# Deeper software pipelining in the attention stage, and a six-slot ring for merged rows in the merge stage

A Trainium2 kernel in raw Bass, reviewed for correctness before it was run.

## The reference

~~~python
import numpy as np
import jax
import jax.numpy as jnp
def _softmax(x, axis=-1):
    return jax.nn.softmax(x, axis=axis)
def _gelu(x):
    return jax.nn.gelu(x, approximate=True)
def _silu(x):
    return jax.nn.silu(x)
def _sigmoid(x):
    return jax.nn.sigmoid(x)
def _layernorm(x, axis=-1, eps=1e-05):
    m = jnp.mean(x, axis=axis, keepdims=True)
    v = jnp.var(x, axis=axis, keepdims=True)
    return (x - m) / jnp.sqrt(v + eps)
def _scatter_add(tgt, idx, src, axis=0):
    return tgt.at[idx].add(src)
def _segment_sum(src, seg, n):
    return jax.ops.segment_sum(src, seg, n)
kernel_name = 'mk_gnn_resnorm_d2_gnn_r32_48600b'
def setup_inputs(seed: int=0):
    np.random.seed(seed)
    _w = jnp.asarray
    def _rec_inputs():
        import jax
        import jax.numpy as jnp
        _gk = jax.random.key(seed)
        x = -0.000202 + 1 * jax.random.normal(jax.random.fold_in(_gk, 1), (50000, 128), jnp.float32)
        src = jax.random.randint(jax.random.fold_in(_gk, 2), (50000,), 0, 50000, jnp.int32)
        dst = jax.random.randint(jax.random.fold_in(_gk, 3), (50000,), 0, 50000, jnp.int32)
        _o = jnp.argsort(dst, stable=True)
        src = src[_o]
        dst = dst[_o]
        edge_type_32 = jax.random.randint(jax.random.fold_in(_gk, 14), (50000,), 0, 32, jnp.int32)
        return (x, src, dst, edge_type_32)
    x, src, dst, edge_type_32 = _rec_inputs()
    def _L0_gnn_setup():
        import jax, jax.numpy as jnp
        import numpy as np
        N = 50000
        E = 25000
        IN = 128
        OUT = 128
        H = 4
        C = OUT // H
        G = 64
        NEG_SLOPE = 0.2
        GN_EPS = 1e-05
        key = jax.random.key(seed)
        ks = jax.random.split(key, 6)
        x = jax.random.normal(ks[0], (N, IN), dtype=jnp.float32)
        edge_index = jax.random.randint(ks[1], (2, E), 0, N, dtype=jnp.int32)
        batch = jnp.sort(jax.random.randint(ks[2], (N,), 0, G, dtype=jnp.int32))
        s = float(np.sqrt(6.0 / (IN + H * C)))
        Wl = jax.random.uniform(ks[3], (IN, H * C), jnp.float32, -s, s)
        Wr = jax.random.uniform(ks[4], (IN, H * C), jnp.float32, -s, s)
        sa = float(np.sqrt(6.0 / (C + 1)))
        att = jax.random.uniform(ks[5], (H, C), jnp.float32, -sa, sa)
        bias_conv = jnp.zeros((H * C,), jnp.float32)
        gn_weight = jnp.ones((OUT,), jnp.float32)
        gn_bias = jnp.zeros((OUT,), jnp.float32)
        gn_mean_scale = jnp.ones((OUT,), jnp.float32)
        return {'x': x, 'edge_index': edge_index, 'batch': batch, 'Wl': Wl, 'Wr': Wr, 'att': att, 'bias_conv': bias_conv, 'gn_weight': gn_weight, 'gn_bias': gn_bias, 'gn_mean_scale': gn_mean_scale}
    _L0_gnn_all = _L0_gnn_setup()
    _L0_gnn_in = {k: v for k, v in _L0_gnn_all.items() if k in ('Wl', 'Wr', 'att', 'bias_conv', 'gn_weight', 'gn_bias', 'gn_mean_scale')}
    del _L0_gnn_all
    def _L1_gnn_setup():
        import jax, jax.numpy as jnp
        import numpy as np
        N_NODES = 3125
        N_EDGES = 50000
        D = 128
        N_RELS = 32
        N_BASES = 4
        N_LAYERS = 2
        key = jax.random.key(seed)
        ks = jax.random.split(key, 8)
        feat = jax.random.normal(ks[0], (N_NODES, D), dtype=jnp.float32)
        src = jax.random.randint(ks[1], (N_EDGES,), 0, N_NODES, dtype=jnp.int32)
        dst = jax.random.randint(ks[2], (N_EDGES,), 0, N_NODES, dtype=jnp.int32)
        etype = jax.random.randint(ks[3], (N_EDGES,), 0, N_RELS, dtype=jnp.int32)
        scale = 1.0 / np.sqrt(D)
        basis = jax.random.normal(ks[4], (N_LAYERS, N_BASES, D, D), dtype=jnp.float32) * scale
        comp = jax.random.normal(ks[5], (N_LAYERS, N_RELS, N_BASES), dtype=jnp.float32)
        loop_w = jax.random.normal(ks[6], (N_LAYERS, D, D), dtype=jnp.float32) * scale
        bias = jnp.zeros((N_LAYERS, D), dtype=jnp.float32)
        return {'feat': feat, 'src': src, 'dst': dst, 'etype': etype, 'basis': basis, 'comp': comp, 'loop_w': loop_w, 'bias': bias}
    _L1_gnn_all = _L1_gnn_setup()
    _L1_gnn_in = {k: v for k, v in _L1_gnn_all.items() if k in ('basis', 'comp', 'loop_w', 'bias')}
    del _L1_gnn_all
    return {'x': x, 'src': src, 'dst': dst, 'edge_type_32': edge_type_32, 'L0_gnn_Wl': _L0_gnn_in['Wl'], 'L0_gnn_Wr': _L0_gnn_in['Wr'], 'L0_gnn_att': _L0_gnn_in['att'], 'L0_gnn_bias_conv': _L0_gnn_in['bias_conv'], 'L0_gnn_gn_weight': _L0_gnn_in['gn_weight'], 'L0_gnn_gn_bias': _L0_gnn_in['gn_bias'], 'L0_gnn_gn_mean_scale': _L0_gnn_in['gn_mean_scale'], 'L1_gnn_basis': _L1_gnn_in['basis'], 'L1_gnn_comp': _L1_gnn_in['comp'], 'L1_gnn_loop_w': _L1_gnn_in['loop_w'], 'L1_gnn_bias': _L1_gnn_in['bias']}
def reference(x, src, dst, edge_type_32, L0_gnn_Wl, L0_gnn_Wr, L0_gnn_att, L0_gnn_bias_conv, L0_gnn_gn_weight, L0_gnn_gn_bias, L0_gnn_gn_mean_scale, L1_gnn_basis, L1_gnn_comp, L1_gnn_loop_w, L1_gnn_bias):
    import jax
    import jax.numpy as jnp
    def _L0_gnn_ref(x, edge_index, batch, Wl, Wr, att, bias_conv, gn_weight, gn_bias, gn_mean_scale):
        import jax, jax.numpy as jnp
        import numpy as np
        N = 50000
        E = 25000
        IN = 128
        OUT = 128
        H = 4
        C = OUT // H
        G = 64
        NEG_SLOPE = 0.2
        GN_EPS = 1e-05
        n = x.shape[0]
        loop = jnp.arange(n, dtype=edge_index.dtype)
        src = jnp.concatenate([edge_index[0], loop])
        dst = jnp.concatenate([edge_index[1], loop])
        xl = (x @ Wl).reshape(n, H, C)
        xr = (x @ Wr).reshape(n, H, C)
        m = xl[src] + xr[dst]
        e = jax.nn.leaky_relu(m, NEG_SLOPE)
        logits = jnp.einsum('ehc,hc->eh', e, att)
        amax = jax.ops.segment_max(logits, dst, num_segments=n)
        ex = jnp.exp(logits - amax[dst])
        denom = jax.ops.segment_sum(ex, dst, num_segments=n)
        alpha = ex / (denom[dst] + 1e-16)
        out = jax.ops.segment_sum(alpha[:, :, None] * xl[src], dst, num_segments=n)
        out = out.reshape(n, H * C) + bias_conv
        ones = jnp.ones((n, 1), out.dtype)
        cnt = jnp.maximum(jax.ops.segment_sum(ones, batch, num_segments=G), 1.0)
        mean = jax.ops.segment_sum(out, batch, num_segments=G) / cnt
        out_c = out - mean[batch] * gn_mean_scale
        var = jax.ops.segment_sum(out_c * out_c, batch, num_segments=G) / cnt
        y = out_c / jnp.sqrt(var[batch] + GN_EPS) * gn_weight + gn_bias
        return jax.nn.elu(y)
    def _L1_gnn_ref(feat, src, dst, etype, basis, comp, loop_w, bias):
        import jax, jax.numpy as jnp
        import numpy as np
        N_NODES = 3125
        N_EDGES = 50000
        D = 128
        N_RELS = 32
        N_BASES = 4
        N_LAYERS = 2
        n_nodes = feat.shape[0]
        n_layers, n_bases = (basis.shape[0], basis.shape[1])
        h = feat
        for l in range(n_layers):
            h_src = h[src]
            c = comp[l][etype]
            msg = c[:, 0:1] * (h_src @ basis[l, 0])
            for b in range(1, n_bases):
                msg = msg + c[:, b:b + 1] * (h_src @ basis[l, b])
            agg = jax.ops.segment_sum(msg, dst, num_segments=n_nodes)
            h = jnp.tanh(agg + h @ loop_w[l] + bias[l])
        return h
    edge_index = jnp.stack([src, dst])
    batch0 = jnp.zeros((50000,), jnp.int32)
    x = _layernorm(x + _L0_gnn_ref(x, edge_index, batch0, L0_gnn_Wl, L0_gnn_Wr, L0_gnn_att, L0_gnn_bias_conv, L0_gnn_gn_weight, L0_gnn_gn_bias, L0_gnn_gn_mean_scale), axis=-1)
    x = _layernorm(x + _L1_gnn_ref(x, src, dst, edge_type_32, L1_gnn_basis, L1_gnn_comp, L1_gnn_loop_w, L1_gnn_bias), axis=-1)
    return x
_drawn_inputs = setup_inputs
def setup_inputs(seed=0):
    import zlib
    import numpy as np
    out = dict(_drawn_inputs(seed))
    spreads = {'L0_gnn_bias_conv': (0.0, 0.51),
     'L0_gnn_gn_weight': (1.0, 0.2),
     'L0_gnn_gn_bias': (0.0, 0.1),
     'L0_gnn_gn_mean_scale': (1.0, 0.6),
     'L1_gnn_bias': (0.0, 0.1)}
    factors = {}
    for name, (base, spread) in spreads.items():
        noise = np.random.default_rng([zlib.crc32(name.encode()), seed]).standard_normal(out[name].shape)
        drawn = base * np.exp(spread * noise) if base else spread * noise
        out[name] = jnp.asarray(drawn.astype(out[name].dtype))
    for name, factor in factors.items():
        out[name] = (out[name] * factor).astype(out[name].dtype)
    return out
~~~

## The kernel before

This version passed the check below.

Parts that the change does not touch are left out, as marked.

~~~python
from contextlib import ExitStack
import concourse.bass as bass
from concourse import mybir
F32 = mybir.dt.float32
I32 = mybir.dt.int32
ALU = mybir.AluOpType
ACT = mybir.ActivationFunctionType
AX = mybir.AxisListType
P = 128
D = 128
H = 4
C = D // H
BASES = 4
RELS = 32
LAYERS = 2
N = 50000
E = 50000
NT = 13
GROUP = NT * P
NG = N // GROUP
TAIL = N - NG * GROUP
LAST = NG // 2
NODE_TILES = NG * NT + 1
ET = 392
EG = 7
EGROUPS = ET // EG
EITER = EGROUPS // 2
FULL_E = (P - 1) * ET
REST_E = E - FULL_E
EPAD = P * ET
FAR = 65536
PAD_DST = 65535
LOW = 1e30
SLOPE = 0.2
EPS = 1e-5
def chunks(tiles):
    return [(c, t, min(4, tiles - t)) for c, t in enumerate(range(0, tiles, 4))]
def after(eng, sem, count):
    if not isinstance(count, int) or count > 0:
        eng.wait_ge(sem, count)
CHAINS = 4
ROWS = 100
TE = 125
TILES_E = CHAINS * ROWS
GAP = 256
SLOTS = TE + 1
WIDE = D + 2 * H + 1
WIDTHS = (WIDE, D, D)
W_ROWS = N + CHAINS * GAP + P
RING = 6
YBANKS = (1, 2, 3, 4, 7)
QUADS = NODE_TILES // 4 + 1
# ... lines 53 to 101 left out
def gnn_kernel(nc, x, src, dst, etype, Wl, Wr, att, bias_conv, gn_weight, gn_bias, gn_mean_scale,
               basis, comp, loop_w, bias, out):
    ctx = ExitStack()
    with ctx:
        def sb(name, shape, dt=F32):
            return ctx.enter_context(nc.sbuf_tensor(name, shape, dt))
        def sem(name):
            return ctx.enter_context(nc.semaphore(name))
        def sems(name):
            return [sem(f"{name}{k}") for k in range(2)]
        xl_d = nc.dram_tensor("xl_d", [N, D], F32).ap()
        conv_d = nc.dram_tensor("conv_d", [N, D], F32).ap()
        x1_d = nc.dram_tensor("x1_d", [N, D], F32).ap()
        w_d = [nc.dram_tensor(f"w{l}_d", [W_ROWS, WIDTHS[l]], F32).ap() for l in range(LAYERS + 1)]
        rowt_d = nc.dram_tensor("rowt_d", [TILES_E + 1, P], F32).ap()
        dlast_d = nc.dram_tensor("dlast_d", [TILES_E], F32).ap()
        drop_d = nc.dram_tensor("drop_d", [ROWS, CHAINS, H, P], F32).ap()
        h1_d = nc.dram_tensor("h1_d", [N, D], F32).ap()
        pad_d = nc.dram_tensor("pad_d", [EPAD], I32).ap()
        sorted_d = [nc.dram_tensor(f"sorted_{n}_d", [E, 1], I32).ap() for n in ("src", "dst", "etype")]
# ... lines 122 to 205 left out
        psum = [ctx.enter_context(nc.psum_tensor(f"bank{k}", [P, 512], F32)) for k in range(8)]
# ... lines 207 to 233 left out
        ag_cp, ag_arg, ag_exp, cv_ok, cv_sq, cv_mm = (
            sem("ag_cp"), sem("ag_arg"), sem("ag_exp"), sem("cv_ok"), sem("cv_sq"), sem("cv_mm"))
        zeroed, gn_var, gn_std, gn_ok = sem("zeroed"), sem("gn_var"), sem("gn_std"), sem("gn_ok")
        nx_in, nx_used, nx_ok, nx_out = sems("nx_in"), sems("nx_used"), sems("nx_ok"), sems("nx_out")
# ... lines 238 to 245 left out
        r = ({n: sem(f"r_{n}") for n in (
            "t_ps", "t_cp", "y_ps", "first", "y_used", "s_ok", "carry", "c_ps", "c_cp",
            "zero_ok", "zero_out", "bridge_in", "bridge_ok", "bridge_out",
            "nt_ps", "nt_cp", "sel_ok", "m_ps", "z_ok", "th_ok", "u_ok", "var_ok", "norm_ok", "nh_ok")}
            | {n: [sem(f"r_{n}{k}") for k in range(3)] for n in ("h_in", "nh_out")}
            | {n: [sem(f"r_{n}{k}") for k in range(RING)] for n in ("n_in", "nw_in")}
            | {"w_out": [sem(f"r_w_out{c}") for c in range(CHAINS)]})
        def counts_before(l):
# ... lines 254 to 261 left out
            lists_with_first = {
                "n_in": [16 * len(range(k, QUADS, RING)) + 16 * (k == last % RING) for k in range(RING)],
                "nw_in": [64 * len(range(k, QUADS, RING)) - 16 * (k == last % RING) for k in range(RING)],
                "nh_out": [16 * len(range(k, QUADS, 3)) + 16 * (k == last % 3) for k in range(3)]}
            return ({n: l * v for n, v in per.items()} | {n: (l + 1) * v for n, v in with_first.items()}
                    | {n: [l * v for v in vs] for n, vs in lists.items()}
                    | {n: [(l + 1) * v for v in vs] for n, vs in lists_with_first.items()})
# ... lines 269 to 273 left out
        def if_unsorted(eng):
            eng.wait_ge(order_known, 1)
            return eng.If(eng.value_load(unsorted_i[0:1, 0:1]) > 0)
        block = ctx.enter_context(nc.Block())
        tile_node, fresh, rank = (tile_f[:, k, :, :] for k in range(3))
# ... lines 279 to 282 left out
        slot_tables = (slot_src, slot_dst, slot_row, slot_open, slot_node, slot_etype, slot_last)
        def of_row(table, i):
            return table[:, :].rearrange("p (c i) -> p c i", c=CHAINS)[:, :, i:i + 1]
        def quad(k, s, width=D):
            return work[k][:, s * 4 * width:(s + 1) * 4 * width].rearrange("p (t d) -> p t d", d=width)
        def packed(q, width):
            return quad((5, 0)[q % RING // 3], q % 3, width)
        def h_rows(q):
            return quad((6, 1)[q % RING // 3], q % 3)
        def x_rows(q):
            return quad((11, 2)[q % RING // 3], q % 3)
        def addresses(eng, row, least=0):
            return nc.values_load_multi_w_load_instructions(
                row, engines=[eng.engine], min_val=least, max_val=N + CHAINS * GAP,
                skip_runtime_bounds_check_because="a rank is below the number of edges, plus a gap for each chain")[1]
        def load_packed(eng, l, q, first, last):
            last = min(last, quad_tiles(q))
            if first < last:
                for t, at in zip(range(first, last), addresses(eng, node_at[q:q + 1, first:last])):
# ... lines 302 to 305 left out
        def wait_rows(eng, l, q):
            before = counts_before(l)["n_in"][q % RING]
            eng.wait_ge(r["n_in"][q % RING], before + (32 if l == 1 else 16) * (q // RING + (2 if q == QUADS - 1 else 1)))
        def node_quad(dram, q, tile, load):
            pairs = []
            whole = min(4, (N - 4 * q * P) // P)
            if whole:
                pairs.append((tile[:, 0:whole, :], dram[4 * q * P:(4 * q + whole) * P, :].rearrange("(t p) d -> p t d", p=P)))
            if whole < quad_tiles(q):
                pairs.append((tile[0:TAIL, whole, :], dram[N - TAIL:N, :]))
            return [(a, b) if load else (b, a) for a, b in pairs]
        edge_rows = lambda a, o=0: a[o:o + FULL_E].rearrange("(p t) -> p t", t=ET)
        @block.sync
        def _(sp):
            def load_tables(src_a, dst_a, etype_a, into):
                for k, a in enumerate((src_a, dst_a, etype_a)):
                    sp.dma_start(raw[:, k, :, :], a.rearrange("(c i p) -> i c p", c=CHAINS, p=TE)).then_inc(into, 16)
                sp.dma_start(before_i[1:ROWS, 0:1], dst_a[TE - 1:TE - 1 + (ROWS - 1) * TE]
# ... lines 324 to 383 left out
            def load_own(q):
                if q >= 3:
                    sp.wait_ge(qt_ps, q - 2)
                for to, part in node_quad(x, q, quad(9, q % 3), True):
                    sp.dma_start(to, part).then_inc(q_in[q % 3], 16)
            def save_xl(q):
                sp.wait_ge(ql_cp, q + 1)
                for to, part in node_quad(xl_d, q, quad(11, q % 3), False):
                    sp.dma_start(to, part).then_inc(xl_out[q % 3], 16)
            def save_sums(i):
                sp.wait_ge(ec_cp, i + 1)
                for c, at in enumerate(addresses(sp, edge_at[i:i + 1, :])):
                    if i:
                        sp.wait_ge(ew_out[c], 16 * i)
# ... lines 398 to 403 left out
            sp.dma_start(rowt_d[0:TILES_E, :].rearrange("(c i) w -> i c w", c=CHAINS), rowt[:, :, :]).then_inc(rowt_out, 16)
            sp.dma_start(rowt_d[TILES_E:TILES_E + 1, :], far_row[:, :]).then_inc(rowt_out, 16)
            sp.wait_ge(dlast_out, 16)
            sp.dma_start(dlast_b[:, :], dlast_d.partition_broadcast(P)).then_inc(dlast_in, 16)
            for i in range(ROWS + 3):
                if i + 2 < ROWS:
                    load_drop(i + 2)
                if i + 2 < QUADS:
                    load_own(i + 2)
                if 1 <= i <= QUADS:
                    save_xl(i - 1)
                if i >= 3:
                    save_sums(i - 3)
            for c in range(CHAINS):
                sp.wait_ge(ew_out[c], 16 * ROWS)
            for k in range(3):
                sp.wait_ge(xl_out[k], counts_before(0)["nh_out"][k])
            sp.wait_ge(zero_ok, 1)
            at = addresses(sp, end_at[0:1, 0:1])[0]
            sp.dma_start(w_d[0][bass.ds(at, P), :], work[6][:, 0:WIDE]).then_inc(zero_out, 16)
            sp.wait_ge(zero_out, 16)
            for k, c in enumerate(range(CHAINS - 1, 0, -1)):
                head = work[5][:, 0:WIDE]
                at = addresses(sp, edge_at[0:1, c:c + 1], GAP)[0]
# ... lines 428 to 432 left out
            def load_merge(q):
# ... lines 434 to 436 left out
                load_packed(sp, -1, q, 0, 3)
                for to, part in node_quad(xl_d, q, h_rows(q), True):
                    sp.dma_start(to, part).then_inc(r["n_in"][q % RING], 16)
            for q in range(QUADS):
                load_merge(q)
            end_stage(sp, 2)
            def load_nx(i, s, rows, tiles):
                after(sp, nx_used[s], i)
                load(conv_d, 0, nx_in, i, s, rows, tiles)
                load(x, 2, nx_in, i, s, rows, tiles)
            def save_nx(i, s, rows, tiles):
# ... lines 448 to 452 left out
            for l in range(LAYERS):
                was, width = counts_before(l), D
                for i in range(ROWS):
                    sp.wait_ge(r["c_cp"], was["c_cp"] + i + 1)
                    for c, at in enumerate(addresses(sp, edge_at[i:i + 1, :])):
                        if i:
                            sp.wait_ge(r["w_out"][c], was["w_out"][c] + 16 * i)
# ... lines 460 to 465 left out
                sp.wait_ge(r["zero_out"], was["zero_out"] + 16)
                for k, c in enumerate(range(CHAINS - 1, 0, -1)):
                    head = work[5][:, 0:width]
                    at = addresses(sp, edge_at[0:1, c:c + 1], GAP)[0]
# ... lines 470 to 474 left out
                def load_group(q):
# ... lines 476 to 478 left out
                    for to, part in node_quad((x1_d, h1_d)[l], q, h_rows(q), True):
                        sp.dma_start(to, part).then_inc(r["n_in"][q % RING], 16)
                    if l:
                        if q >= RING:
                            sp.wait_ge(r["u_ok"], was["u_ok"] + q - RING + 1)
                        for to, part in node_quad(x1_d, q, x_rows(q), True):
                            sp.dma_start(to, part).then_inc(r["n_in"][q % RING], 16)
                for q in range(RING - 2):
                    load_group(q)
# ... lines 488 to 492 left out
        def _(pool):
# ... lines 494 to 514 left out
            def column(s, k, t):
                return bass.IndirectOffsetOnAxis(ap=idx_st[:, s, k, t:t + 1], axis=0)
            pool.wait_ge(order_seen, 1)
            pool.partition_all_reduce(unsorted[:, 1:2], unsorted[:, 0:1], P, bass.bass_isa.ReduceOp.max).then_inc(order_all, 1)
            with if_unsorted(pool):
                pool.wait_ge(places_ok, 1)
                pool.wait_ge(branch_in, 16 * 6)
                for k, (table, dram) in enumerate(zip((src_i, dst_i, etype_i), sorted_d)):
                    def move(g):
                        after(pool, moved, 16 * (k * ET + g * EG))
                        at = bass.ds(g * EG, EG)
                        pool.tensor_copy(idx_st[:, 0, 0, :], xr_idx[:, at])
# ... lines 527 to 529 left out
                        for t in range(EG):
                            pool.indirect_dma_start(dram, column(0, 0, t), idx_st[:, 0, 1, t:t + 1], None,
                                                    bounds_check=E - 1, oob_is_err=False).then_inc(moved, 16)
                    in_pairs(pool, move, EGROUPS)
                pool.wait_ge(moved, 16 * 3 * ET)
# ... lines 535 to 542 left out
                                                bass.IndirectOffsetOnAxis(ap=table[:, a:a + 1], axis=0)).then_inc(e_in[i % 3], 16)
            pool.wait_ge(tile_ok, 1)
            pool.wait_ge(rowt_out, 32)
            for g in range(4):
                pool.indirect_dma_start(node_row[:, g, :], None, rowt_d,
                                        bass.IndirectOffsetOnAxis(ap=tile_at[:, g:g + 1], axis=0)).then_inc(tile_in, 16)
            end_stage(pool, 1)
            for q in range(QUADS):
                pool.wait_ge(cv_ok, q + 1)
                for to, part in node_quad(conv_d, q, quad(10, q % 3), False):
                    pool.dma_start(to, part).then_inc(r["nh_out"][q % 3], 16)
            for k in range(3):
                pool.wait_ge(r["nh_out"][k], counts_before(0)["nh_out"][k])
            end_stage(pool, 2)
            def inverse_row_deviation(i, s, rows, tiles):
                pool.wait_ge(nx_v, 2 * i + s + 1)
                after(pool, nx_ok[s], i)
                pool.tensor_tensor(affine[0:rows, s, 0, 0:tiles], rstd[0:rows, 0, 0:tiles], neg_half[0:rows, 0:tiles],
                                   ALU.pow).then_inc(nx_r, 1)
            node_groups(pool, inverse_row_deviation)
            end_stage(pool, 3)
            for l in range(LAYERS):
# ... lines 565 to 582 left out
                def save_group(q):
                    pool.wait_ge(r["nh_ok"], was["nh_ok"] + q + 1)
                    for to, part in node_quad((h1_d, out)[l], q, quad(10, q % 3), False):
                        pool.dma_start(to, part).then_inc(r["nh_out"][q % 3], 16)
                lag = (0, 2)[l]
                for q in range(QUADS + lag):
# ... lines 589 to 592 left out
                for k in range(3):
                    pool.wait_ge(r["nh_out"][k], counts_before(l + 1)["nh_out"][k])
                end_stage(pool, 5 + 2 * l)
        @block.tensor
        def _(pe):
            pe.wait_ge(consts, 11)
            pe.wait_ge(weights_in, 16 * 10)
            A, B, LEFT, BOTH, SMALL, HOT = (psum[k] for k in (0, 1, 2, 3, 4, 7))
# ... lines 601 to 610 left out
                for c in range(CHAINS):
                    last = pe.transpose(psum[1 + k][:, c * ROWS:(c + 1) * ROWS], slots[:, k, c, :], ident[0:ROWS, 0:ROWS])
                last.then_inc(slot_ps, 1)
            pe.wait_ge(pos_ok, 1)
            pe.wait_ge(slot_cp, 5)
            pe.wait_ge(comp_in, 16 * CHAINS * LAYERS)
            def turn_edges(i):
                pe.wait_ge(e_in[i % 3], 128 * (i // 3 + 1))
                if i:
                    pe.wait_ge(qt_cp, min(i, QUADS))
                    pe.wait_ge(xd_cp, i)
                for c in range(CHAINS):
                    pe.transpose(A[:, c * P:(c + 1) * P], quad(0, i % 3)[:, c, :], ident[:, :])
                for c in range(CHAINS):
                    last = pe.transpose(B[:, c * P:(c + 1) * P], quad(1, i % 3)[:, c, :], ident[:, :])
                last.then_inc(tx_ps, 1)
            def project_edges(i):
                pe.wait_ge(xs_cp, i + 1)
                pe.wait_ge(xd_cp, i + 1)
                if i:
                    pe.wait_ge(ql_cp, min(i, QUADS))
                    pe.wait_ge(qm_cp, min(i, QUADS))
                for c in range(CHAINS):
                    at = slice(c * P, (c + 1) * P)
                    xs, xd = quad(5, i % 2)[:, c, :], quad(6, i % 2)[:, c, :]
                    pe.matmul(LEFT[:, at], xs, w_lr[:, 0:D], start=True, stop=True)
                    pe.matmul(BOTH[:, at], xs, w_lr[:, 0:D], start=True, stop=False)
                    last = pe.matmul(BOTH[:, at], xd, w_lr[:, D:2 * D], start=False, stop=True)
                last.then_inc(pj_ps, 1)
            def turn_own(q):
                pe.wait_ge(q_in[q % 3], 16 * (q // 3 + 1) + (16 if q == QUADS - 1 else 0))
                pe.wait_ge(xs_cp, q + 1)
                for t in range(4):
                    last = pe.transpose(A[:, t * P:(t + 1) * P], quad(9, q % 3)[:, t, :], ident[:, :])
                last.then_inc(qt_ps, 1)
            def project_own(q):
                pe.wait_ge(qt_cp, q + 1)
                pe.wait_ge(l_cp, q + 1)
                pe.wait_ge(m_cp, q + 1)
                for t in range(4):
                    at = slice(t * P, (t + 1) * P)
                    pe.matmul(LEFT[:, at], quad(10, q % 2)[:, t, :], w_lr[:, 0:D], start=True, stop=True)
                    last = pe.matmul(BOTH[:, at], quad(10, q % 2)[:, t, :], w_sum[:, :], start=True, stop=True)
                last.then_inc(qp_ps, 1)
            def turn_logits(i):
                pe.wait_ge(lg_ok, i + 1)
                if i:
                    pe.wait_ge(ex_ok, i)
                pe.transpose(SMALL[0:CHAINS * H, 0:P], logit[:, i % 2, :], ident[:, :]).then_inc(tg_ps, 1)
            def turn_back(i):
                pe.wait_ge(arg_ok, i + 1)
                n = CHAINS * H
# ... lines 663 to 680 left out
                    for k in range(4):
                        last = pe.transpose(HOT[:, k * P:(k + 1) * P], hot[n % 2][:, k * P:(k + 1) * P], ident[:, :])
                    last.then_inc(hot_ps, 1)
                if i % 4 == 2:
                    pe.wait_ge(hot_cp, n + 1)
                    for k in range(4):
                        last = pe.matmul(HOT[:, k * 32:(k + 1) * 32], hot_t[n % 2][:, k * P:(k + 1) * P],
                                         comp_x[:, :, :, :].rearrange("q l c b -> q (l c b)"), start=True, stop=True)
                    last.then_inc(coef_ps, 1)
            for i in range(ROWS + 2):
                if 1 <= i <= ROWS:
                    turn_logits(i - 1)
                if i < ROWS:
                    turn_edges(i)
                    project_edges(i)
                if 1 <= i <= ROWS:
                    turn_back(i - 1)
                if i < QUADS:
                    turn_own(i)
                if i >= 2:
                    compact(i - 2)
                if i < QUADS:
                    project_own(i)
                if i < ROWS:
                    weigh(i)
            end_stage(pe, 1)
            pe.wait_ge(zeroed, 1)
            for b in range(2):
                pe.matmul(psum[b][:, :], ones[:, :], work[12][:, 0:512], start=True, stop=False, skip_group_check=True)
            def gather_sums(q):
                pe.wait_ge(r["sel_ok"], q + 1)
                wait_packed(pe, -1, q)
                if q >= 2:
                    pe.wait_ge(ag_cp, q - 1)
                for t in range(quad_tiles(q)):
                    o = t % 2 * (D + 2 * H)
                    last = pe.matmul(psum[2 + 2 * (q % 2) + t // 2][:, o:o + D + 2 * H], quad(8, q % 3)[:, t, :],
                                     packed(q, WIDE)[:, t, 0:D + 2 * H], start=True, stop=True)
                last.then_inc(r["m_ps"], 1)
            def sums(q):
                pe.wait_ge(cv_sq, q + 1)
                n = quad_tiles(q)
                whole = n if tile_rows(4 * q + n - 1) == P else n - 1
                for b, rows in enumerate((quad(10, q % 3), quad(4, q % 2))):
                    last = pe.matmul(psum[b][:, 0:whole * D], ones[:, :], rows[:, 0:whole, :].rearrange("p t d -> p (t d)"),
                                     start=False, stop=False, skip_group_check=True)
                    if whole < n:
                        last = pe.matmul(psum[b][:, whole * D:n * D], ones[0:TAIL, :], rows[0:TAIL, whole, :],
                                         start=False, stop=False, skip_group_check=True)
                last.then_inc(cv_mm, 1)
            for u in range(QUADS // 2 + 1):
                if 2 * u < QUADS:
                    gather_sums(2 * u)
                    gather_sums(2 * u + 1)
                if u:
                    sums(2 * u - 2)
                    sums(2 * u - 1)
            end_stage(pe, 2)
            end_stage(pe, 3)
            for l in range(LAYERS):
                was, width = counts_before(l), D
                per_bank = 4
                def turn(i):
                    pe.wait_ge(r["h_in"][i % 3], was["h_in"][i % 3] + 64 * (i // 3 + 1))
                    if i:
                        pe.wait_ge(r["t_cp"], was["t_cp"] + i)
# ... lines 747 to 781 left out
                def turn_nodes(q):
# ... lines 783 to 785 left out
                    for t in range(quad_tiles(q)):
                        rows = tile_rows(4 * q + t)
                        last = pe.transpose(psum[q % 2][:, t * P:t * P + rows], h_rows(q)[0:rows, t, :], ident[0:rows, 0:rows])
                    last.then_inc(r["nt_ps"], 1)
                def update(q):
# ... lines 791 to 809 left out
        def _(act):
            st = Steps(act, act_steps)
            A, B, LEFT, BOTH, SMALL, HOT = (psum[k] for k in (0, 1, 2, 3, 4, 7))
            for k in range(7):
                act.wait_ge(idx_ps if k < 2 else slot_ps, k + 1 if k < 2 else k - 1)
                act.activation(slot_tables[k][:, :], psum[1 + k][:, 0:TILES_E], ACT.Copy).then_inc(idx_cp if k < 2 else slot_cp, 1)
            def flat(k, s):
                return work[k][:, s * 512:(s + 1) * 512]
            def edges_turned(i):
                act.wait_ge(tx_ps, i + 1)
                if i >= 2:
                    act.wait_ge(pj_ps, i - 1)
                act.activation(flat(5, i % 2), A[:, :], ACT.Copy).then_inc(xs_cp, 1)
                act.activation(flat(6, i % 2), B[:, :], ACT.Copy).then_inc(xd_cp, 1)
            def edges_projected(i):
                act.wait_ge(pj_ps, i + 1)
                if i >= 3:
                    act.wait_ge(v_ok, i - 2)
                act.activation(flat(7, i % 3), LEFT[:, :], ACT.Copy).then_inc(l_cp, 1)
                if i >= 2:
                    act.wait_ge(lg_ok, i - 1)
                act.activation(flat(8, i % 2), BOTH[:, :], ACT.Copy).then_inc(m_cp, 1)
            def own_turned(q):
                act.wait_ge(qt_ps, q + 1)
                if q >= 2:
                    act.wait_ge(qp_ps, q - 1)
                act.activation(flat(10, q % 2), A[:, :], ACT.Copy).then_inc(qt_cp, 1)
            def own_projected(q):
                act.wait_ge(qp_ps, q + 1)
                after(act, xl_out[q % 3], 16 * (q // 3))
                act.activation(flat(11, q % 3), LEFT[:, :], ACT.Copy).then_inc(ql_cp, 1)
                if q >= 2:
                    act.wait_ge(ql_ok, q - 1)
                act.activation(flat(12, q % 2), BOTH[:, :], ACT.Copy).then_inc(qm_cp, 1)
            def logits_turned(i):
                act.wait_ge(tg_ps, i + 1)
                if i >= 2:
                    act.wait_ge(arg_ok, i - 1)
                act.activation(logit_t[:, i % 2, :], SMALL[0:CHAINS * H, 0:P], ACT.Copy).then_inc(tg_cp, 1)
            def gains(i):
                act.wait_ge(tb_ps, i + 1)
                if i >= 2:
# ... lines 852 to 866 left out
                if i % 4 == 1:
                    act.wait_ge(hot_ps, n + 1)
                    if n >= 2:
                        act.wait_ge(coef_ps, n - 1)
                    act.activation(hot_t[n % 2], HOT[:, :], ACT.Copy).then_inc(hot_cp, 1)
                if i % 4 == 2:
                    act.wait_ge(coef_ps, n + 1)
                    act.activation(coef[:, 4 * n:4 * n + 4, :, :, :].rearrange("p i l c b -> p (i l c b)"),
                                   HOT[:, 0:128], ACT.Copy).then_inc(coef_cp, 1)
            for i in range(ROWS + 2):
                if 1 <= i <= ROWS:
                    logits_turned(i - 1)
                if i < ROWS:
                    edges_turned(i)
                    edges_projected(i)
                if 1 <= i <= ROWS:
                    gains(i - 1)
                if i < QUADS:
                    own_turned(i)
                if i >= 2:
                    compacted(i - 2)
                if i < QUADS:
                    own_projected(i)
                if i < ROWS:
                    weigh(i)
            for k in range(CHAINS - 1):
                act.wait_ge(join_arg, k + 1)
                act.activation(join[:, 4:6, :], join[:, 2:4, :], ACT.Exp).then_inc(join_exp, 1)
            end_stage(act, 1)
            def agg_of(q):
                return work[2 + q // 2 % 2][:, q % 2 * 4 * (D + 2 * H):(q % 2 + 1) * 4 * (D + 2 * H)].rearrange(
                    "p (t d) -> p t d", d=D + 2 * H)
            def aggregated(q):
# ... lines 900 to 903 left out
                for b in range(2):
                    m = min(2, n - 2 * b)
                    last = act.activation(agg_of(q)[:, 2 * b:2 * b + m, :],
                                          psum[2 + 2 * (q % 2) + b][:, 0:m * (D + 2 * H)].rearrange("p (t d) -> p t d", d=D + 2 * H),
                                          ACT.Copy)
                last.then_inc(ag_cp, 1)
            def share_exps(u):
                act.wait_ge(ag_arg, u + 1)
                act.activation(shares[:, u % 2, :, :, :], parts[:, u % 2, :, :, :], ACT.Exp).then_inc(ag_exp, 1)
            def squares(q):
                n = quad_tiles(q)
                act.wait_ge(cv_ok, q + 1)
                if q >= 2:
                    act.wait_ge(cv_mm, q - 1)
                act.activation(quad(4, q % 2)[:, 0:n, :], quad(10, q % 3)[:, 0:n, :], ACT.Square).then_inc(cv_sq, 1)
            def last_load(q):
                if q < QUADS:
                    if q >= RING:
                        act.wait_ge(r["m_ps"], q - RING + 1)
                    load_packed(act, -1, q, 3, 4)
            for q in range(4):
                last_load(q)
            for u in range(QUADS // 2 + 1):
                if 2 * u < QUADS:
                    aggregated(2 * u)
                    last_load(2 * u + 4)
                    aggregated(2 * u + 1)
                    last_load(2 * u + 5)
                    share_exps(u)
                if u:
                    squares(2 * u - 2)
                    squares(2 * u - 1)
            act.wait_ge(gn_var, 1)
            act.activation(stat[:, 5, :], stat[:, 4, :], ACT.Sqrt).then_inc(gn_std, 1)
            end_stage(act, 2)
            def elu_part(i, s, rows, tiles):
                act.wait_ge(nx_y, 2 * i + s + 1)
                w = tiles * D
                st.did(act.activation(work[8][0:rows, 0:w], work[6][0:rows, 0:w], ACT.Relu, scale=-1.0))
                st.wait()
                act.activation(work[7][0:rows, 0:w], work[8][0:rows, 0:w], ACT.Exp, scale=-1.0).then_inc(nx_e, 1)
            def elu_step(group, following):
# ... lines 946 to 948 left out
                act.wait_ge(nx_n, 2 * i + s + 1)
                after(act, nx_out[s], 16 * i)
                for t in range(tiles):
                    ins = act.activation(tiles_of(4 + s)[0:rows, t, :], tiles_of(9 + s)[0:rows, t, :], ACT.Identity,
# ... lines 953 to 1042 left out
        def _(dve):
# ... lines 1044 to 1179 left out
            dve.wait_ge(slot_cp, 5)
            def flat(k, s):
                return work[k][:, s * 512:(s + 1) * 512]
            def by_head(a):
                return a.rearrange("p t (h c) -> p t h c", h=H)
            def attend(m, m_quad, to, ok):
                st.did(dve.scalar_tensor_tensor(m, m, SLOPE, m, ALU.mult, ALU.max))
                st.wait()
                st.did(dve.tensor_tensor(m_quad, m_quad, over_tiles(att_b[:, :], P, 4), ALU.mult))
                st.wait()
                dve.tensor_reduce(to, by_head(m_quad), AX.X, ALU.add).then_inc(ok, 1)
            def slot_matrix(i):
                if i >= 3:
# ... lines 1193 to 1197 left out
            def maxima(i):
# ... lines 1199 to 1203 left out
                if i >= 2:
                    dve.wait_ge(tb_ps, i - 1)
                for to in (run_max[:, 0:1], lg[:, 0:1]):
                    st.did(dve.tensor_copy(to, carried) if i else dve.memset(to, 0.0))
                st.did(dve.tensor_tensor_scan(run_max[:, 1:SLOTS], gap[:, 1:SLOTS], lg[:, 1:SLOTS], carried if i else 0.0,
                                              ALU.add, ALU.max))
# ... lines 1210 to 1238 left out
                for k in range(4):
                    last = dve.tensor_tensor(hot[n % 2][:, k * P:(k + 1) * P].rearrange("p (c r) -> p c r", c=CHAINS),
                                             of_row(slot_etype, i + k).to_broadcast([P, CHAINS, RELS]),
                                             rel_id[:, :].unsqueeze(1).to_broadcast([P, CHAINS, RELS]), ALU.is_equal)
                last.then_inc(hot_ok, 1)
            for i in range(ROWS + 1):
                if i:
                    slot_matrix(i - 1)
                    maxima(i - 1)
                if i < ROWS:
                    dve.wait_ge(m_cp, i + 1)
                    if i >= 2:
                        dve.wait_ge(tg_ps, i - 1)
                    attend(flat(8, i % 2), quad(8, i % 2), logit[:, i % 2, :].rearrange("p (t h) -> p t h", h=H), lg_ok)
                if i:
                    values(i - 1)
                if i < QUADS:
                    dve.wait_ge(qm_cp, i + 1)
                    attend(flat(12, i % 2), quad(12, i % 2), self_logit[:, 4 * i:4 * i + 4, :], ql_ok)
                if i % 4 == 0 and i < ROWS:
                    hot_types(i)
            dve.wait_ge(ec_cp, ROWS)
            dve.memset(work[6][:, 0:WIDE], 0.0).then_inc(zero_ok, 1)
            for k, c in enumerate(range(CHAINS - 1, 0, -1)):
                head = work[5][0:1, 0:WIDE].rearrange("p (t d) -> p t d", t=1)
                kept = quad(3, (ROWS - 1) % 3, WIDE)[0:1, c - 1:c, :]
                cont = shared[0:1, c:c + 1]
                of_head = lambda a: a.unsqueeze(1)
# ... lines 1267 to 1308 left out
            for c in range(1, CHAINS):
                to = node_f if c < CHAINS - 1 else node_at[:, :]
                st.did(dve.tensor_tensor(to, node_f, regions[:, c - 1, :], ALU.add))
                st.wait()
            end_stage(dve, 1)
# ... lines 1314 to 1326 left out
            def pair_of(u):
                return work[2 + u % 2][:, 0:8 * (D + 2 * H)].rearrange("p (t d) -> p t d", d=D + 2 * H)
            def share_args(u):
                agg, own = pair_of(u), self_logit[:, 8 * u:8 * u + 8, :]
# ... lines 1331 to 1342 left out
            def merged(u):
# ... lines 1344 to 1349 left out
                st.did(dve.scalar_tensor_tensor(den.rearrange("p t h -> p (t h)"), den.rearrange("p t h -> p (t h)"), 1e-16,
                                                own.rearrange("p t h -> p (t h)"), ALU.add, ALU.add))
                st.wait()
                st.did(dve.reciprocal(inv, den))
                st.wait()
                st.did(dve.tensor_tensor(edge, edge, inv, ALU.mult))
                st.did(dve.tensor_tensor(own, own, inv, ALU.mult))
                for q in (2 * u, 2 * u + 1):
                    n, at = quad_tiles(q), slice(4 * (q % 2), 4 * (q % 2) + quad_tiles(q))
                    conv, xl = quad(10, q % 3)[:, 0:n, :], h_rows(q)[:, 0:n, :]
                    wait_rows(dve, -1, q)
                    after(dve, r["nh_out"][q % 3], 16 * (q // 3))
                    if q >= 3:
                        dve.wait_ge(cv_mm, q - 2)
                    st.wait()
                    st.did(dve.tensor_tensor(by_head(conv), by_head(agg[:, at, 0:D]), per_head(edge[:, at, :]), ALU.mult))
                    st.did(dve.tensor_tensor(by_head(xl), by_head(xl), per_head(own[:, at, :]), ALU.mult))
                    st.wait()
                    dve.tensor_tensor(conv, conv, xl, ALU.add).then_inc(cv_ok, 1)
            node_matrix(-1, 0)
            node_matrix(-1, 1)
            for u in range(QUADS // 2 + 1):
                if 2 * u + 2 < QUADS:
# ... lines 1373 to 1377 left out
                if u:
                    merged(u - 1)
            dve.wait_ge(cv_mm, QUADS)
            for b in range(2):
                st.did(dve.tensor_reduce(stat[:, b, :], psum[b][:, :].rearrange("p (k d) -> p d k", d=D), AX.X, ALU.add))
# ... lines 1383 to 1534 left out
_INS = ['x', 'src', 'dst', 'edge_type_32', 'L0_gnn_Wl', 'L0_gnn_Wr', 'L0_gnn_att', 'L0_gnn_bias_conv',
        'L0_gnn_gn_weight', 'L0_gnn_gn_bias', 'L0_gnn_gn_mean_scale', 'L1_gnn_basis', 'L1_gnn_comp',
        'L1_gnn_loop_w', 'L1_gnn_bias']
def kernel(**inputs):
# ... lines 1539 to 1544 left out
    for name in _INS:
        a = _np.ascontiguousarray(inputs[name])
        arrays[f"in_{name}_dram"] = a
        args.append(nc.dram_tensor(f"in_{name}_dram", a.shape, _mybir.dt.from_np(a.dtype), kind="ExternalInput").ap())
    args.append(nc.dram_tensor("out_0_dram", (N, D), _mybir.dt.float32, kind="ExternalOutput").ap())
# ... lines 1550 to 1553 left out
~~~

## The change

The change loosens two pipelined stages so that engines wait less on each other. In the attention stage, edge transposes run one trip ahead, the projection and save of the nodes' own rows trail by one trip and their logits by two, with wait counts shifted to match. In the merge stage, merged rows move from three slots of `work[10]` to six slots over `work[10]` and `work[7]`. Squares get three slots, and the squares and column sums lag the merge by one more pair.

~~~diff
--- before.py
+++ after.py
@@ -288,8 +288,10 @@
         def packed(q, width):
             return quad((5, 0)[q % RING // 3], q % 3, width)
         def h_rows(q):
             return quad((6, 1)[q % RING // 3], q % 3)
+        def merged_rows(q):
+            return quad((10, 7)[q % RING // 3], q % 3)
         def x_rows(q):
             return quad((11, 2)[q % RING // 3], q % 3)
         def addresses(eng, row, least=0):
             return nc.values_load_multi_w_load_instructions(
@@ -409,10 +411,10 @@
                 if i + 2 < ROWS:
                     load_drop(i + 2)
                 if i + 2 < QUADS:
                     load_own(i + 2)
-                if 1 <= i <= QUADS:
-                    save_xl(i - 1)
+                if 2 <= i <= QUADS + 1:
+                    save_xl(i - 2)
                 if i >= 3:
                     save_sums(i - 3)
             for c in range(CHAINS):
                 sp.wait_ge(ew_out[c], 16 * ROWS)
@@ -548,9 +550,9 @@
                                         bass.IndirectOffsetOnAxis(ap=tile_at[:, g:g + 1], axis=0)).then_inc(tile_in, 16)
             end_stage(pool, 1)
             for q in range(QUADS):
                 pool.wait_ge(cv_ok, q + 1)
-                for to, part in node_quad(conv_d, q, quad(10, q % 3), False):
+                for to, part in node_quad(conv_d, q, merged_rows(q), False):
                     pool.dma_start(to, part).then_inc(r["nh_out"][q % 3], 16)
             for k in range(3):
                 pool.wait_ge(r["nh_out"][k], counts_before(0)["nh_out"][k])
             end_stage(pool, 2)
@@ -616,21 +618,22 @@
             pe.wait_ge(comp_in, 16 * CHAINS * LAYERS)
             def turn_edges(i):
                 pe.wait_ge(e_in[i % 3], 128 * (i // 3 + 1))
                 if i:
-                    pe.wait_ge(qt_cp, min(i, QUADS))
                     pe.wait_ge(xd_cp, i)
+                if i >= 2:
+                    pe.wait_ge(qt_cp, min(i - 1, QUADS))
                 for c in range(CHAINS):
                     pe.transpose(A[:, c * P:(c + 1) * P], quad(0, i % 3)[:, c, :], ident[:, :])
                 for c in range(CHAINS):
                     last = pe.transpose(B[:, c * P:(c + 1) * P], quad(1, i % 3)[:, c, :], ident[:, :])
                 last.then_inc(tx_ps, 1)
             def project_edges(i):
                 pe.wait_ge(xs_cp, i + 1)
                 pe.wait_ge(xd_cp, i + 1)
-                if i:
-                    pe.wait_ge(ql_cp, min(i, QUADS))
-                    pe.wait_ge(qm_cp, min(i, QUADS))
+                if i >= 2:
+                    pe.wait_ge(ql_cp, min(i - 1, QUADS))
+                    pe.wait_ge(qm_cp, min(i - 1, QUADS))
                 for c in range(CHAINS):
                     at = slice(c * P, (c + 1) * P)
                     xs, xd = quad(5, i % 2)[:, c, :], quad(6, i % 2)[:, c, :]
                     pe.matmul(LEFT[:, at], xs, w_lr[:, 0:D], start=True, stop=True)
@@ -638,16 +641,16 @@
                     last = pe.matmul(BOTH[:, at], xd, w_lr[:, D:2 * D], start=False, stop=True)
                 last.then_inc(pj_ps, 1)
             def turn_own(q):
                 pe.wait_ge(q_in[q % 3], 16 * (q // 3 + 1) + (16 if q == QUADS - 1 else 0))
-                pe.wait_ge(xs_cp, q + 1)
+                pe.wait_ge(xs_cp, q + 2)
                 for t in range(4):
                     last = pe.transpose(A[:, t * P:(t + 1) * P], quad(9, q % 3)[:, t, :], ident[:, :])
                 last.then_inc(qt_ps, 1)
             def project_own(q):
                 pe.wait_ge(qt_cp, q + 1)
-                pe.wait_ge(l_cp, q + 1)
-                pe.wait_ge(m_cp, q + 1)
+                pe.wait_ge(l_cp, q + 2)
+                pe.wait_ge(m_cp, q + 2)
                 for t in range(4):
                     at = slice(t * P, (t + 1) * P)
                     pe.matmul(LEFT[:, at], quad(10, q % 2)[:, t, :], w_lr[:, 0:D], start=True, stop=True)
                     last = pe.matmul(BOTH[:, at], quad(10, q % 2)[:, t, :], w_sum[:, :], start=True, stop=True)
@@ -686,22 +689,24 @@
                     for k in range(4):
                         last = pe.matmul(HOT[:, k * 32:(k + 1) * 32], hot_t[n % 2][:, k * P:(k + 1) * P],
                                          comp_x[:, :, :, :].rearrange("q l c b -> q (l c b)"), start=True, stop=True)
                     last.then_inc(coef_ps, 1)
+            turn_edges(0)
             for i in range(ROWS + 2):
+                if i + 1 < ROWS:
+                    turn_edges(i + 1)
                 if 1 <= i <= ROWS:
                     turn_logits(i - 1)
                 if i < ROWS:
-                    turn_edges(i)
                     project_edges(i)
-                if 1 <= i <= ROWS:
-                    turn_back(i - 1)
                 if i < QUADS:
                     turn_own(i)
                 if i >= 2:
                     compact(i - 2)
-                if i < QUADS:
-                    project_own(i)
+                if 1 <= i <= ROWS:
+                    turn_back(i - 1)
+                if 1 <= i <= QUADS:
+                    project_own(i - 1)
                 if i < ROWS:
                     weigh(i)
             end_stage(pe, 1)
             pe.wait_ge(zeroed, 1)
@@ -720,22 +725,22 @@
             def sums(q):
                 pe.wait_ge(cv_sq, q + 1)
                 n = quad_tiles(q)
                 whole = n if tile_rows(4 * q + n - 1) == P else n - 1
-                for b, rows in enumerate((quad(10, q % 3), quad(4, q % 2))):
+                for b, rows in enumerate((merged_rows(q), quad(4, q % 3))):
                     last = pe.matmul(psum[b][:, 0:whole * D], ones[:, :], rows[:, 0:whole, :].rearrange("p t d -> p (t d)"),
                                      start=False, stop=False, skip_group_check=True)
                     if whole < n:
                         last = pe.matmul(psum[b][:, whole * D:n * D], ones[0:TAIL, :], rows[0:TAIL, whole, :],
                                          start=False, stop=False, skip_group_check=True)
                 last.then_inc(cv_mm, 1)
-            for u in range(QUADS // 2 + 1):
+            for u in range(QUADS // 2 + 2):
                 if 2 * u < QUADS:
                     gather_sums(2 * u)
                     gather_sums(2 * u + 1)
-                if u:
-                    sums(2 * u - 2)
-                    sums(2 * u - 1)
+                if u >= 2:
+                    sums(2 * u - 4)
+                    sums(2 * u - 3)
             end_stage(pe, 2)
             end_stage(pe, 3)
             for l in range(LAYERS):
                 was, width = counts_before(l), D
@@ -872,22 +877,24 @@
                 if i % 4 == 2:
                     act.wait_ge(coef_ps, n + 1)
                     act.activation(coef[:, 4 * n:4 * n + 4, :, :, :].rearrange("p i l c b -> p (i l c b)"),
                                    HOT[:, 0:128], ACT.Copy).then_inc(coef_cp, 1)
+            edges_turned(0)
             for i in range(ROWS + 2):
+                if i + 1 < ROWS:
+                    edges_turned(i + 1)
                 if 1 <= i <= ROWS:
                     logits_turned(i - 1)
                 if i < ROWS:
-                    edges_turned(i)
                     edges_projected(i)
-                if 1 <= i <= ROWS:
-                    gains(i - 1)
                 if i < QUADS:
                     own_turned(i)
                 if i >= 2:
                     compacted(i - 2)
-                if i < QUADS:
-                    own_projected(i)
+                if 1 <= i <= ROWS:
+                    gains(i - 1)
+                if 1 <= i <= QUADS:
+                    own_projected(i - 1)
                 if i < ROWS:
                     weigh(i)
             for k in range(CHAINS - 1):
                 act.wait_ge(join_arg, k + 1)
@@ -912,28 +919,29 @@
                 act.activation(shares[:, u % 2, :, :, :], parts[:, u % 2, :, :, :], ACT.Exp).then_inc(ag_exp, 1)
             def squares(q):
                 n = quad_tiles(q)
                 act.wait_ge(cv_ok, q + 1)
-                if q >= 2:
-                    act.wait_ge(cv_mm, q - 1)
-                act.activation(quad(4, q % 2)[:, 0:n, :], quad(10, q % 3)[:, 0:n, :], ACT.Square).then_inc(cv_sq, 1)
+                if q >= 3:
+                    act.wait_ge(cv_mm, q - 2)
+                act.activation(quad(4, q % 3)[:, 0:n, :], merged_rows(q)[:, 0:n, :], ACT.Square).then_inc(cv_sq, 1)
             def last_load(q):
                 if q < QUADS:
                     if q >= RING:
                         act.wait_ge(r["m_ps"], q - RING + 1)
                     load_packed(act, -1, q, 3, 4)
             for q in range(4):
                 last_load(q)
-            for u in range(QUADS // 2 + 1):
+            for u in range(QUADS // 2 + 2):
                 if 2 * u < QUADS:
                     aggregated(2 * u)
                     last_load(2 * u + 4)
                     aggregated(2 * u + 1)
                     last_load(2 * u + 5)
+                if u >= 2:
+                    squares(2 * u - 4)
+                    squares(2 * u - 3)
+                if 2 * u < QUADS:
                     share_exps(u)
-                if u:
-                    squares(2 * u - 2)
-                    squares(2 * u - 1)
             act.wait_ge(gn_var, 1)
             act.activation(stat[:, 5, :], stat[:, 4, :], ACT.Sqrt).then_inc(gn_std, 1)
             end_stage(act, 2)
             def elu_part(i, s, rows, tiles):
@@ -1244,18 +1252,19 @@
             for i in range(ROWS + 1):
                 if i:
                     slot_matrix(i - 1)
                     maxima(i - 1)
+                if 2 <= i <= QUADS + 1:
+                    q = i - 2
+                    dve.wait_ge(qm_cp, q + 1)
+                    attend(flat(12, q % 2), quad(12, q % 2), self_logit[:, 4 * q:4 * q + 4, :], ql_ok)
                 if i < ROWS:
                     dve.wait_ge(m_cp, i + 1)
                     if i >= 2:
                         dve.wait_ge(tg_ps, i - 1)
                     attend(flat(8, i % 2), quad(8, i % 2), logit[:, i % 2, :].rearrange("p (t h) -> p t h", h=H), lg_ok)
                 if i:
                     values(i - 1)
-                if i < QUADS:
-                    dve.wait_ge(qm_cp, i + 1)
-                    attend(flat(12, i % 2), quad(12, i % 2), self_logit[:, 4 * i:4 * i + 4, :], ql_ok)
                 if i % 4 == 0 and i < ROWS:
                     hot_types(i)
             dve.wait_ge(ec_cp, ROWS)
             dve.memset(work[6][:, 0:WIDE], 0.0).then_inc(zero_ok, 1)
@@ -1355,13 +1364,13 @@
                 st.did(dve.tensor_tensor(edge, edge, inv, ALU.mult))
                 st.did(dve.tensor_tensor(own, own, inv, ALU.mult))
                 for q in (2 * u, 2 * u + 1):
                     n, at = quad_tiles(q), slice(4 * (q % 2), 4 * (q % 2) + quad_tiles(q))
-                    conv, xl = quad(10, q % 3)[:, 0:n, :], h_rows(q)[:, 0:n, :]
+                    conv, xl = merged_rows(q)[:, 0:n, :], h_rows(q)[:, 0:n, :]
                     wait_rows(dve, -1, q)
-                    after(dve, r["nh_out"][q % 3], 16 * (q // 3))
-                    if q >= 3:
-                        dve.wait_ge(cv_mm, q - 2)
+                    after(dve, r["nh_out"][q % 3], 16 * (q // 3 - 1))
+                    if q >= RING:
+                        dve.wait_ge(cv_mm, q - RING + 1)
                     st.wait()
                     st.did(dve.tensor_tensor(by_head(conv), by_head(agg[:, at, 0:D]), per_head(edge[:, at, :]), ALU.mult))
                     st.did(dve.tensor_tensor(by_head(xl), by_head(xl), per_head(own[:, at, :]), ALU.mult))
                     st.wait()
~~~

## The check

The check is the build for the chip, then a run in the instruction-level simulator with its race detector on. The run must end, and the outputs must be finite and agree with the reference within bounds. The ways it can end:

A. it passes
B. a data race: two accesses to the same memory (SBUF, PSUM or DRAM) that nothing orders, a PSUM bank conflict among them
C. a semaphore race: a wait that different increments can meet, or an increment or clear that is not ordered with a wait and can change what the wait sees
D. deadlock or hang: instructions wait on each other for ever, whether the build finds the cycle, the simulator stops, or the run times out
E. NaN or inf turns up in an output or on the way
F. wrong values: finite, but they differ from the reference by more than the check allows
G. a read of memory that was never written or still holds another tile's data, or an access out of bounds
H. the build refuses the kernel: no space, an operand or instruction that the hardware rules do not allow, or a check of the builder such as low-precision accumulation
I. the chip stops the program with an error

## The review, before the run

Constants: N = 50000 gives QUADS = 98. Quad 97 has two whole tiles and a tail of 80 rows. ROWS = 100 and RING = 6.

**Attention stage, bank A.** PE order is now te(0), te(1), to(0), te(2), to(1), and so on. `turn_edges(i)` waits for `xd_cp >= i` and, from i = 2, for `qt_cp >= i-1`. These cover the reads of te(i-1) and to(i-2). `turn_own(q)` waits for `xs_cp >= q+2`, the copy of te(q+1). For q = 97 that is 99 of 100. Safe.

**LEFT and BOTH.** The order is pe(0), pe(1), po(0), pe(2), po(1). From i = 2, `ql_cp` and `qm_cp >= i-1` cover po(i-2), and on ACT that copy follows edges_projected(i-1). pe(1) has no direct wait for the copies of pe(0). However, `turn_edges(2)` runs before it on PE and waits for `qt_cp >= 1`. On ACT, own_turned(0) follows edges_projected(0). Safe. `project_own(q)` waits for `l_cp` and `m_cp >= q+2`, which matches.

**work[5], [6], [10], [11], [12].** `pj_ps >= i-1`, `qp_ps >= q-1`, `xl_out` and `ql_ok >= q-1` still name the previous reader of each slot. `save_xl(i-2)` runs to i = 99 and the own attend on DVE also to i = 99, so all 98 quads are covered.

**Deadlock, attention.** In trip i, `compact(i-2)` appears to need only values(i-2) from DVE trip i-1. `turn_back(i-1)` needs maxima(i-1), which needs the logits copied early in ACT trip i. `po(i-1)` needs edges_projected(i), earlier in the same ACT trip. No cycle was found; the bodies of `compact` and `gains` are not shown.

**Deadlock, merge.** PE and ACT now run u to 50, so sums(96) and sums(97) are issued and `cv_mm >= QUADS` is met. squares(2u-3) needs sums(2u-6), from PE trip u-1. merged(u-1) needs at most sums(2u-7), from PE trip u-2. No cycle.

**Merge buffers.** `quad(4, q % 3)` is guarded by `cv_mm >= q-2`. In `merged_rows(q)` the PE and ACT readers of quad q-6 are covered by `cv_mm >= q - RING + 1`. `work[7]` shows no other user in this stage, though some lines are hidden.

**Least trusted: `nh_out` in the merge.** The third reader of a merged slot is Pool's store to `conv_d`. There are now six slots, but that store still increments `r["nh_out"][q % 3]`, one of three semaphores. DVE guards reuse with `after(dve, r["nh_out"][q % 3], 16 * (q // 3 - 1))`.

Take q = 6. The wait is `nh_out[0] >= 16`, meant for the store of quad 0. Pool issues the store of quad 3 once `cv_ok >= 4`, without waiting for the store of quad 0. DVE's write of quad 3 had no `nh_out` wait either, since 16*(1-1) = 0. So both stores can be in flight, each adding up to 16 to `nh_out[0]`. Some increments of quad 3 with some of quad 0 can reach 16 while quad 0 is still being read.

The Trainium skill (DMA: Bandwidth & Descriptors) says a completion count is the sum of separately finishing engines. It asks for one semaphore per in-flight slot.

The old wait, `16 * (q // 3)`, demanded everything issued so far on that semaphore, so only one store could be outstanding. Other rings keep that discipline: `n_in` and `nw_in` have RING semaphores, and `ew_out[c]` stores are serialised by SP. Here nothing orders quad 3's increments after the wait. `cv_mm` says nothing about the store.

The final totals on `nh_out` are still right, so the stage would end. The arithmetic is also unchanged, so wrong values are unlikely in simulator order. The race detector should object to the wait first. It would pass only if stores from one queue count as completing in order.

Chances: A 0.21, B 0.09, C 0.62, D 0.03, E 0.01, F 0.02, G 0.01, H 0.01, I 0.00.

Forecast: C

## The result

The version failed with a semaphore race.

~~~text
SemaphoreRace: DVE (I-57162) waits for semaphore $235 r_nh_out0 >= 16, which can be met by Pool (I-21272) (incremented it to 16) and also by Pool (I-21278) (incremented it to 32): on hardware the wait may pass after either.
~~~

## The repair

A later version passed the same check. Against the failing version:

~~~diff
--- before.py
+++ after.py
@@ -544,18 +544,19 @@
                         pool.indirect_dma_start(quad(k, i % 3)[:, c, :], None, x,
                                                 bass.IndirectOffsetOnAxis(ap=table[:, a:a + 1], axis=0)).then_inc(e_in[i % 3], 16)
             pool.wait_ge(tile_ok, 1)
             pool.wait_ge(rowt_out, 32)
             for g in range(4):
                 pool.indirect_dma_start(node_row[:, g, :], None, rowt_d,
                                         bass.IndirectOffsetOnAxis(ap=tile_at[:, g:g + 1], axis=0)).then_inc(tile_in, 16)
             end_stage(pool, 1)
             for q in range(QUADS):
+                after(pool, r["nh_out"][q % 3], 16 * (q // 3))
                 pool.wait_ge(cv_ok, q + 1)
                 for to, part in node_quad(conv_d, q, merged_rows(q), False):
                     pool.dma_start(to, part).then_inc(r["nh_out"][q % 3], 16)
             for k in range(3):
                 pool.wait_ge(r["nh_out"][k], counts_before(0)["nh_out"][k])
             end_stage(pool, 2)
             def inverse_row_deviation(i, s, rows, tiles):
                 pool.wait_ge(nx_v, 2 * i + s + 1)
                 after(pool, nx_ok[s], i)
~~~

## Why

The change gave merged rows six slots but left their stores on three semaphores. `merged_rows(q)` uses `work[10]` for quads 0 to 2 of each six and `work[7]` for quads 3 to 5. Quad 6 is therefore the first to return to the slot of quad 0. Pool's store of quad q still increments `r["nh_out"][q % 3]`, so quads 0, 3 and 6 share `r_nh_out0`.

DVE guards reuse with `after(dve, r["nh_out"][q % 3], 16 * (q // 3 - 1))`. On `r_nh_out0` the threshold is 16 only when q // 3 = 2 and q % 3 = 0, so the wait in the message is that of q = 6. It is meant to say that the store of quad 0 has finished reading `work[10]`.

The increments to 16 and to 32 are the first two on that semaphore, from the stores of quads 0 and 3. The instruction numbers agree. Each early Pool trip emits one wait and one store, so three trips are six instructions, and I-21272 and I-21278 are six apart.

Nothing orders those two stores. Pool issues the second after `pool.wait_ge(cv_ok, q + 1)`, which says only that DVE has written the quads up to 3. For q = 3, DVE's own threshold is 16 * (1 - 1) = 0, and `after` emits no wait for that. Both stores can be in flight, so either can carry the count across 16.

Before the change DVE waited for `16 * (q // 3)`. At q = 3 that was 16, so DVE wrote quad 3 only once the store of quad 0 had landed, and `cv_ok` passed that order on to Pool. The old wait protected the slot and also kept the stores of one semaphore apart. Lowering it by 16 kept the first property in intent and dropped the second. The same holds on `r_nh_out1` and `r_nh_out2`, and at later trips; the tool reports one case.

The repair adds one line in the Pool loop: `after(pool, r["nh_out"][q % 3], 16 * (q // 3))`, ahead of the `cv_ok` wait. At q = 3 it demands 16, which is everything issued so far on that semaphore, so only the store of quad 0 can meet it. The store of quad 3 is issued after that. When DVE at q = 6 sees 16 or more, the store of quad 0 has landed.

This is a cure: the wait now implies what it was written to imply. At most one quad per semaphore has its store outstanding (two transfers for the last quad), three quads in all, while six slots remain. The added wait closes no cycle, since it waits only for stores that Pool itself has already issued.

The last quad also counts out. For q = 97 the threshold is 16 * 32 = 512, and 32 earlier stores used `r_nh_out1`. Its two stores bring the total to 544, the value of `nh_out` for k = 1 in `counts_before(0)`, given that `last` names quad 97.

The rest of the change has no part in this fault. The repaired version passed with the lead and lag in the attention stage, the three slots for squares, the longer loops to `QUADS // 2 + 2` and the `cv_mm` thresholds all as they were. Six semaphores, one per slot, with the totals in `counts_before` and their waits adapted, should also remove this race if the kernel has three more semaphores to spare; not run.

The evidence does not settle whether any run would have lost data, or how often.

## On a chip

Harm on a chip is possible: increments of quads 0 and 3 could add up to 16 while some engines still read quad 0, and DVE would then overwrite those rows, so that `conv_d` could receive parts of quad 6. This rests on the Trainium skill's DMA: Bandwidth & Descriptors page, which says each of up to 16 engines adds its own increment and reports stale data when two DMAs in flight shared a semaphore; no chip run of this kernel is shown.

## The review in hindsight

The review named the fault, its place and the letter. The step that decided it was to take the new wait at the first trip where it bites and list every store that could be outstanding on that semaphore. It worked q = 6 to a threshold of 16. It then noticed that "DVE's write of quad 3 had no `nh_out` wait either, since 16*(1-1) = 0". That left the stores of quads 0 and 3 free to add up, and the message names increments to exactly 16 and 32.

It also asked what the old threshold had done besides protect the slot: "demanded everything issued so far on that semaphore". That explains why the earlier version passed with the same three semaphores.

Its remark that the `ew_out[c]` stores "are serialised by SP" describes the form the repair took, a wait by the issuing engine before its next store. Its checks of the attention stage and of the merge loops agree with the repaired version, which passed with those lines unchanged.

## What to carry to other kernels

When a ring gets more slots, check that its DMA semaphores grow with it, or that the issuer waits for its previous DMA on the same semaphore before it starts the next. A DMA wait that asks for less than everything that may have been issued on its semaphore does not show that a given transfer has landed unless something orders the later ones behind it. Before lowering a threshold, ask which other engine's issue the old wait held back.
